# A change to a kernel

A Trainium2 kernel in Tile for eight cores. Each change is traced through the code before it is run; then its result is given, and at the end why.

## The inputs

From the reference program:

~~~python
kernel_name = 'mk_seq_postln_d1_jaxref_r8_1f2560'
_drawn_inputs = setup_float32
def setup_float32(seed: int=0):
    np.random.seed(seed)
    _w = jnp.asarray
    def _L0_attn_setup():
        import jax, jax.numpy as jnp
        import numpy as np
        import math
        NUM_HEADS = 16
        key = jax.random.key(0)
        ks = jax.random.split(key, 5)
        B, S, D = (2, 256, 256)
        scale = 1.0 / math.sqrt(D)
        return {'x': jax.random.normal(ks[0], (B, S, D), dtype=jnp.float32), 'Wq': jax.random.normal(ks[1], (D, D), dtype=jnp.float32) * scale, 'Wk': jax.random.normal(ks[2], (D, D), dtype=jnp.float32) * scale, 'Wv': jax.random.normal(ks[3], (D, D), dtype=jnp.float32) * scale, 'Wp': jax.random.normal(ks[4], (D, D), dtype=jnp.float32) * scale}
    _L0_attn_in = _L0_attn_setup()
    def _L0_ffn_setup():
        import jax, jax.numpy as jnp
        import numpy as np
        H, I, E, K = (256, 96, 8, 2)
        NUM_LOADED = 8
        key = jax.random.key(0)
        ks = jax.random.split(key, 5)
        scale = 0.02
        return {'hidden_states': jax.random.normal(ks[0], (2, 128, H), dtype=jnp.float32), 'router_w': jax.random.normal(ks[1], (E, H), dtype=jnp.float32) * scale, 'gate_w': jax.random.normal(ks[2], (E, I, H), dtype=jnp.float32) * scale, 'up_w': jax.random.normal(ks[3], (E, I, H), dtype=jnp.float32) * scale, 'down_w': jax.random.normal(ks[4], (E, H, I), dtype=jnp.float32) * scale}
    _L0_ffn_in = _L0_ffn_setup()
    _d = {'L0_attn_x': _L0_attn_in['x'], 'L0_attn_Wq': _L0_attn_in['Wq'], 'L0_attn_Wk': _L0_attn_in['Wk'], 'L0_attn_Wv': _L0_attn_in['Wv'], 'L0_attn_Wp': _L0_attn_in['Wp'], 'L0_ffn_router_w': _L0_ffn_in['router_w'], 'L0_ffn_gate_w': _L0_ffn_in['gate_w'], 'L0_ffn_up_w': _L0_ffn_in['up_w'], 'L0_ffn_down_w': _L0_ffn_in['down_w']}
    _x0 = _d['L0_attn_x']
    _d['L0_attn_x'] = jax.random.normal(jax.random.fold_in(jax.random.key(0), 1), (2, 512, 256), dtype=_x0.dtype)
    del _x0
    return _d
def setup_float32(seed=0):
    import zlib
    import numpy as np
    out = dict(_drawn_inputs(seed))
    spreads = {}
    factors = {'L0_ffn_router_w': 8.0,
     'L0_ffn_gate_w': 7.777,
     'L0_ffn_up_w': 7.713,
     'L0_ffn_down_w': 7.692}
    for name, (base, spread) in spreads.items():
        noise = np.random.default_rng([zlib.crc32(name.encode()), seed]).standard_normal(out[name].shape)
        drawn = base * np.exp(spread * noise) if base else spread * noise
        out[name] = jnp.asarray(drawn.astype(out[name].dtype))
    for name, factor in factors.items():
        out[name] = (out[name] * factor).astype(out[name].dtype)
    return out
def setup_inputs():
    return {k: jnp.asarray(v).astype(jnp.bfloat16) for k, v in setup_float32(0).items()}
~~~

## The kernel

This version passes the check below. Lines that stand in the diff are not repeated here, as marked.

~~~python
import concourse.bass as bass
import concourse.tile as tile
from concourse import mybir
from concourse.libnrt import (
    PhysicalAddress,
    get_dma_mask_from_physical,
    logical_to_physical_core_id,
)
# ... lines 9 to 38 stand in the diff
                base = arm.logical - rank
                node = arm.node_id_4
                def addr(r):
                    return PhysicalAddress.from_phys(
                        logical_to_physical_core_id(base + r, node), node_id=node
                    )
                dst = addr(0)
                if rank != 0:
                    m = get_dma_mask_from_physical(arm.pa.phys, dst.phys)
                    cc.remote_dma(
                        every[:, rank, :],
                        y[:],
                        remote_sem=recv,
                        pid=dst.pnc,
                        routing_id=dst.rid,
                        dma_engine_mask=m,
                    )
                else:
                    cc.wait_entry_barrier(synchronizes=[every[:]])
                    n = sum(
                        get_dma_mask_from_physical(addr(r).phys, dst.phys).bit_count()
                        for r in range(1, 8)
                    )
                    cc.wait_inc(recv, n, acquire=[every[:]])
        o0 = out[0, :, :].rearrange("(i j) d -> i j d", j=4)
        o1 = out[1, :, :].rearrange("(i j) d -> i j d", j=4)
# ... lines 65 to 357 stand in the diff
~~~

## The check

Each version is built for the chip and then run in the instruction-level simulator with its race detector on. The run must end, and the outputs must be finite and agree with the reference within bounds. A version can fail by a data race, a semaphore race, a deadlock, NaN or inf, wrong values, a read of memory that it has not written, or a refusal by the build. The simulator fills memory that was never written with NaN and refuses most reads of bytes that still belong to an earlier tile. Tile gives a tile its slot at its first write; tiles of one tag take their slots in the order in which the code first writes them, while other ready work may be reordered; a deadlock over slots is found when the kernel is built.

## Change 1, to the kernel above

~~~diff
--- before.py
+++ after.py
@@ -9,30 +9,32 @@
 BF = mybir.dt.bfloat16
 HF = mybir.dt.float16
 F32 = mybir.dt.float32
+I32 = mybir.dt.int32
+U32 = mybir.dt.uint32
 ALU = mybir.AluOpType
 ACTF = mybir.ActivationFunctionType
+AX = mybir.AxisListType
 EPS = 1e-5
+NEG = -1e30
+SE = (256 * EPS) ** 0.5
+ZLO, ZHI = 1e-30, 1e30
+WARM = 44
 def input_shard_spec():
     return {"L0_attn_x": ("core_a", None, None)}
 def kernel(tc, ins, outs):
     nc = tc.nc
     out = outs[0]
-    x = ins["L0_attn_x"]
-    wq, wk, wv, wp = (ins["L0_attn_W" + c] for c in "qkvp")
-    rw = ins["L0_ffn_router_w"]
-    gw, uw, dw = ins["L0_ffn_gate_w"], ins["L0_ffn_up_w"], ins["L0_ffn_down_w"]
     group = [list(range(8))]
     with (
         tc.sbuf_pool(name="c", bufs=1) as cp,
-        tc.psum_pool(name="ps", bufs=5) as pS,
+        tc.psum_pool(name="ps", bufs=4) as pS,
         tc.psum_pool(name="pt", bufs=2) as pT,
         tc.psum_pool(name="po", bufs=1) as pO,
     ):
         every = cp.tile([128, 8, 256], BF, name="every")
         y = cp.tile([128, 256], BF, name="y")
-        nc.gpsimd.memset(every[:].bitcast(mybir.dt.uint32), 0)
         with tc.collective(replica_groups=group, shared_outs=[every[:]], sems=1) as cc:
-            _body(nc, tc, cp, pS, pT, pO, x, wq, wk, wv, wp, rw, gw, uw, dw, y)
+            Layer(tc, cp, pS, pT, pO, ins, y).run()
             (recv,) = cc.sems
             for arm in tc.SwitchCoreId([mybir.EngineType.Pool]):
                 rank = arm.logical % 8
@@ -65,293 +67,444 @@
         nc.sync.dma_start(out=o0[:, 0, :], in_=y[:])
         nc.scalar.dma_start(out=o1, in_=every[:, 4:8, :])
         nc.sync.dma_start(out=o0[:, 1:4, :], in_=every[:, 1:4, :])
-def _body(nc, tc, cp, pS, pT, pO, x, wq, wk, wv, wp, rw, gw, uw, dw, y):
-    V, A, G, T, SP = nc.vector, nc.scalar, nc.gpsimd, nc.tensor, nc.sync
-    def sb(shape, dt, name):
-        return cp.tile(shape, dt, name=name)
-    xs = sb([128, 4, 256], BF, "xs")
-    SP.dma_start(out=xs[:], in_=x[0, :, :].rearrange("(p j) d -> p j d", j=4))
-    wn = {}
-    for k, w, e in (("k", wk, A), ("q", wq, SP), ("v", wv, A), ("p", wp, SP)):
-        wn[k] = sb([128, 2, 256], BF, "w" + k)
-        e.dma_start(out=wn[k][:], in_=w[:, :].rearrange("(b p) d -> p b d", p=128))
-    gn = sb([128, 6, 256], BF, "gn")
-    un = sb([128, 6, 256], BF, "un")
-    dn = sb([128, 2, 768], BF, "dn")
-    rn = sb([8, 256], BF, "rn")
-    SP.dma_start(
-        out=gn[:], in_=gw[:, :, :].rearrange("e i d -> (e i) d").rearrange("(t p) d -> p t d", p=128)
-    )
-    SP.dma_start(
-        out=un[:], in_=uw[:, :, :].rearrange("e i d -> (e i) d").rearrange("(t p) d -> p t d", p=128)
-    )
-    for hb in range(2):
-        G.dma_start(
-            out=dn[:, hb, :].rearrange("p (e i) -> p e i", e=8),
-            in_=dw[:, hb * 128 : hb * 128 + 128, :].rearrange("e p i -> p e i"),
+class Layer:
+    def __init__(self, tc, cp, pS, pT, pO, ins, y):
+        self.tc, self.nc = tc, tc.nc
+        self.cp, self.pS, self.pT, self.pO = cp, pS, pT, pO
+        self.ins, self.y = ins, y
+    def sb(self, shape, dt, name):
+        return self.cp.tile(shape, dt, name=name)
+    def s_bank(self, name, shape=(128, 512), dt=F32):
+        return self.pS.tile(list(shape), dt, name=name, tag="s")
+    def t_bank(self, name, shape=(128, 1024), dt=BF):
+        return self.pT.tile(list(shape), dt, name=name, tag="t")
+    def run(self):
+        self.load()
+        self.constants()
+        self.project()
+        self.early()
+        self.attention()
+        self.weights()
+        w2, r2, rz = self.rest(self.O, "m")
+        bad = self.check(rz)
+        nc = self.nc
+        flag = nc.values_load(
+            bad[0:1, 0:1],
+            engines=[
+                mybir.EngineType.PE,
+                mybir.EngineType.Activation,
+                mybir.EngineType.DVE,
+                mybir.EngineType.Pool,
+            ],
+            min_val=0,
+            max_val=1,
         )
-    G.dma_start(out=rn[:], in_=rw[:, :])
-    id32 = sb([128, 128], F32, "id32")
-    G.memset(id32[:], 0.0)
-    G.affine_select(
-        out=id32[:], in_=id32[:], compare_op=ALU.not_equal, fill=1.0, base=0,
-        pattern=[[-1, 128]], channel_multiplier=1,
-    )
-    idb = sb([128, 128], BF, "idb")
-    V.tensor_copy(idb[:], id32[:])
-    idh = sb([128, 128], HF, "idh")
-    V.tensor_copy(idh[:], id32[:])
-    cen = sb([128, 2, 256], BF, "cen")
-    G.memset(cen[:], -1.0 / 256)
-    for a in range(2):
-        V.tensor_scalar(
-            out=cen[:, a, a * 128 : a * 128 + 128], in0=id32[:], scalar1=-1.0 / 256, scalar2=None, op0=ALU.add
+        with self.tc.If(flag > 0, preferred_fallthrough_block=False):
+            O = self.attention_true_max()
+            w2b, r2b, _ = self.rest(O, "f")
+            nc.vector.tensor_copy(w2[:], w2b[:])
+            nc.vector.tensor_copy(r2[:], r2b[:])
+        nc.vector.tensor_scalar(out=self.y[:], in0=w2[:, 0:256], scalar1=r2[:], scalar2=None, op0=ALU.mult)
+    def load(self):
+        nc, sb, ins = self.nc, self.sb, self.ins
+        V, A, G, SP = nc.vector, nc.scalar, nc.gpsimd, nc.sync
+        x = ins["L0_attn_x"][0, :, :].rearrange("(p j) d -> p j d", j=4)
+        self.xs = [sb([128, 2, 256], BF, f"xs{i}") for i in range(2)]
+        SP.dma_start(out=self.xs[0][:], in_=x[:, 0:2, :])
+        A.dma_start(out=self.xs[1][:], in_=x[:, 2:4, :])
+        self.wn = {}
+        for k, e in (("k", SP), ("q", A), ("v", SP), ("p", SP)):
+            self.wn[k] = sb([128, 2, 256], BF, "w" + k)
+            e.dma_start(out=self.wn[k][:], in_=ins["L0_attn_W" + k][:, :].rearrange("(b p) d -> p b d", p=128))
+        self.gn = sb([128, 6, 256], BF, "gn")
+        self.un = sb([128, 6, 256], BF, "un")
+        self.dn = sb([128, 2, 768], BF, "dn")
+        self.rn = sb([8, 256], BF, "rn")
+        for t, k in ((self.gn, "gate"), (self.un, "up")):
+            SP.dma_start(
+                out=t[:],
+                in_=ins[f"L0_ffn_{k}_w"][:, :, :].rearrange("e i d -> (e i) d").rearrange("(t p) d -> p t d", p=128),
+            )
+    def constants(self):
+        nc, sb = self.nc, self.sb
+        V, A, G = nc.vector, nc.scalar, nc.gpsimd
+        idb = self.idb = sb([128, 128], BF, "idb")
+        G.memset(idb[:].bitcast(U32), 0)
+        G.affine_select(
+            out=idb[:], in_=idb[:], compare_op=ALU.not_equal, fill=1.0, base=0,
+            pattern=[[-1, 128]], channel_multiplier=1,
         )
-    M0 = sb([128, 32, 4], F32, "M0")
-    G.memset(M0[:], 1.0)
-    for jj in range(4):
-        sl = M0[32 * jj : 32 * jj + 32].rearrange("p a b -> p (a b)")
-        G.affine_select(
-            out=sl, in_=sl, compare_op=ALU.is_ge, fill=0.0, base=-jj, pattern=[[1, 128]], channel_multiplier=-4
+        G.dma_start(out=self.rn[:], in_=self.ins["L0_ffn_router_w"][:, :])
+        nm0 = sb([128, 32, 4], F32, "nm0")
+        G.memset(nm0[:], 0.0)
+        for jj in range(4):
+            sl = nm0[32 * jj : 32 * jj + 32].rearrange("p a b -> p (a b)")
+            G.affine_select(
+                out=sl, in_=sl, compare_op=ALU.is_ge, fill=NEG, base=-jj, pattern=[[1, 128]], channel_multiplier=-4
+            )
+        dw = self.ins["L0_ffn_down_w"]
+        for hb in range(2):
+            G.dma_start(
+                out=self.dn[:, hb, :].rearrange("p (e i) -> p e i", e=8),
+                in_=dw[:, hb * 128 : hb * 128 + 128, :].rearrange("e p i -> p e i"),
+            )
+        self.Vs = sb([128, 4, 16, 17], HF, "Vs")
+        G.memset(self.Vs[:, :, :, 16:17], 1.0)
+        self.PT = []
+        for kt in range(4):
+            self.PT.append(sb([128, 16, 128], BF, f"PT{kt}"))
+            if kt:
+                G.memset(self.PT[kt][:].bitcast(U32)[:, :, 0 : 16 * kt], 0)
+        self.one = sb([128, 1], F32, "one")
+        G.memset(self.one[:], 1.0)
+        self.ones = sb([1, 128], F32, "ones")
+        G.memset(self.ones[:], 1.0)
+        self.se = sb([1, 1], F32, "se")
+        G.memset(self.se[:], SE)
+        self.mh = sb([128, 1], F32, "mh")
+        G.memset(self.mh[:], -0.5)
+        idh = self.idh = sb([128, 128], HF, "idh")
+        V.tensor_copy(idh[:], idb[:])
+        cen = self.cen = sb([128, 2, 256], BF, "cen")
+        V.memset(cen[:], -1.0 / 256)
+        for a in range(2):
+            V.tensor_scalar(
+                out=cen[:, a, a * 128 : a * 128 + 128], in0=idb[:], scalar1=-1.0 / 256, scalar2=None, op0=ALU.add
+            )
+        pm = self.pm = sb([128, 2], F32, "pm")
+        V.reduce_sum(out=pm[:], in_=idb[:].rearrange("p (a r e) -> p r a e", r=2, e=16), axis=AX.XY)
+        self.jv = nc.vector.partition_id() % 4
+        nm = self.nm = sb([128, 32], BF, "nm")
+        V.tensor_copy(nm[:].unsqueeze(2), nm0[:, :, bass.ds(self.jv, 1)])
+        ab = self.ab = sb([128, 1], F32, "ab")
+    def project(self):
+        nc, sb, idb = self.nc, self.sb, self.idb
+        V, A, G, T = nc.vector, nc.scalar, nc.gpsimd, nc.tensor
+        self.O = [self.pO.tile([128, 512], F32, name=f"O{c}", tag=f"o{c}") for c in range(2)]
+        with self.tc.high_priority(offset=-100000):
+            for i in range(WARM):
+                T.matmul(self.O[1][:, 256:384], idb[:], idb[:], start=True, stop=True, skip_group_check=True)
+        xp = [self.t_bank(f"xp{c}", (128, 4, 128)) for c in range(2)]
+        for j in range(4):
+            for c in range(2):
+                T.transpose(xp[c][:, j, :], self.xs[j // 2][:, j % 2, c * 128 : c * 128 + 128], idb[:])
+        xT = [sb([128, 4, 4, 32], BF, f"xT{c}") for c in range(2)]
+        xq = self.xq = [sb([128, 4, 32], BF, f"xq{c}") for c in range(2)]
+        for c in range(2):
+            (A.copy if c else V.tensor_copy)(
+                xT[c][:].rearrange("p k j q -> p j k q"), xp[c][:].rearrange("p j (k q) -> p j k q", k=4)
+            )
+        for c in range(2):
+            V.tensor_copy(xq[c][:].unsqueeze(2), xT[c][:, :, bass.ds(self.jv, 1), :])
+        xTf = [t[:].rearrange("p k j q -> p (k j q)") for t in xT]
+        xqf = self.xqf = [t[:].rearrange("p k q -> p (k q)") for t in xq]
+        def wtrans(k, eng):
+            ps = self.s_bank("w" + k, (128, 2, 256), BF)
+            for db in range(2):
+                for eb in range(2):
+                    T.transpose(
+                        ps[:, db, eb * 128 : eb * 128 + 128], self.wn[k][:, eb, db * 128 : db * 128 + 128], idb[:]
+                    )
+            t = sb([128, 2, 256], BF, f"W{k}T")
+            eng(t[:], ps[:])
+            return t
+        WkT = wtrans("k", V.tensor_copy)
+        WqT = wtrans("q", A.copy)
+        K0, K1 = self.K0, self.K1 = sb([128, 2, 128], HF, "K0"), sb([128, 2, 384], HF, "K1")
+        ps = self.s_bank("k0", (128, 2, 128))
+        for c in range(2):
+            for db in range(2):
+                T.matmul(ps[:, c, :], WkT[:, db, c * 128 : c * 128 + 128], xTf[db][:, 0:128], start=db == 0, stop=db == 1)
+        A.copy(K0[:], ps[:])
+        Qb = self.Qb = sb([128, 2, 2, 128], HF, "Qb")
+        for par in range(2):
+            ps = self.s_bank(f"q{par}", (128, 2, 128))
+            for c in range(2):
+                for db in range(2):
+                    T.matmul(ps[:, c, :], WqT[:, db, c * 128 : c * 128 + 128], xqf[db], start=db == 0, stop=db == 1)
+            if par:
+                A.mul(Qb[:, :, par, :], ps[:], self.pm[:, par : par + 1])
+            else:
+                V.tensor_scalar(
+                    out=Qb[:, :, par, :], in0=ps[:], scalar1=self.pm[:, par : par + 1], scalar2=None, op0=ALU.mult
+                )
+        for c in range(2):
+            ps = self.t_bank(f"k1{c}", (128, 384), F32)
+            for db in range(2):
+                T.matmul(ps[:], WkT[:, db, c * 128 : c * 128 + 128], xTf[db][:, 128:512], start=db == 0, stop=db == 1)
+            V.tensor_copy(K1[:, c, :], ps[:])
+        WvT = wtrans("v", V.tensor_copy)
+        for k2 in range(2):
+            ps = self.t_bank(f"v{k2}", (128, 512), F32)
+            for kk in range(2):
+                kt = 2 * k2 + kk
+                for db in range(2):
+                    T.matmul(
+                        ps[:, kk * 256 : kk * 256 + 256], xTf[db][:, kt * 128 : kt * 128 + 128], WvT[:, db, :],
+                        start=db == 0, stop=db == 1,
+                    )
+            V.tensor_copy(
+                self.Vs[:, 2 * k2 : 2 * k2 + 2, :, 0:16].rearrange("p k h e -> p (k h) e"),
+                ps[:].rearrange("p (k e) -> p k e", e=16),
+            )
+    def early(self):
+        pass
+    def scores(self, out, s, c, kt, qs, **kw):
+        rows = slice(32 * s, 32 * s + 32)
+        k = self.K0[rows, c, :] if kt == 0 else self.K1[rows, c, kt * 128 - 128 : kt * 128]
+        self.nc.tensor.matmul(out, k, self.Qb[rows, c, :, qs], **kw)
+    def attention(self):
+        nc = self.nc
+        V, A, G, T = nc.vector, nc.scalar, nc.gpsimd, nc.tensor
+        PT, Vs, O = self.PT, self.Vs, self.O
+        first = [True, True]
+        def unit(c, hf, kts):
+            ps = self.s_bank(f"s{c}{hf}{kts[0]}")
+            off = 0
+            views = []
+            st = True
+            for kt in kts:
+                nq = 128 - 32 * kt
+                v = ps[:, off : off + 4 * nq].rearrange("p (s r q) -> p s r q", s=2, r=2)
+                for s in range(2):
+                    self.scores(
+                        v[:, s], 2 * hf + s, c, kt, slice(32 * kt, 128), start=st, stop=False, skip_group_check=True
+                    )
+                    st = False
+                views.append((kt, nq, v))
+                off += 4 * nq
+            for kt, nq, v in views:
+                T.matmul(
+                    v[:, :, :, 0:32].rearrange("p s r q -> p (s r) q"), self.idb[:],
+                    self.nm[:].unsqueeze(1).broadcast_to([128, 4, 32]), start=False, stop=True, skip_group_check=True,
+                )
+            for kt, nq, v in views:
+                h0 = 8 * c + 4 * hf
+                A.activation(
+                    PT[kt][:, h0 : h0 + 4, 32 * kt : 128], v.rearrange("p s r q -> p (s r) q"), ACTF.Exp, scale=0.25
+                )
+            for kt, nq, v in views:
+                for h in range(8 * c + 4 * hf, 8 * c + 4 * hf + 4):
+                    g = h % 8
+                    T.matmul(
+                        O[c][:, 17 * g : 17 * g + 17], PT[kt][:, h, :], Vs[:, kt, h, :], start=first[c], stop=kt == 3,
+                        skip_group_check=True,
+                    )
+                    first[c] = False
+        for c in range(2):
+            for kts in ((0,), (1,), (2, 3)):
+                for hf in range(2):
+                    unit(c, hf, kts)
+        A.activation(self.ab[:], self.one[:], ACTF.Silu)
+    def weights(self):
+        nc, sb, idb, cen = self.nc, self.sb, self.idb, self.cen
+        V, A, G, T = nc.vector, nc.scalar, nc.gpsimd, nc.tensor
+        wp = self.wn["p"]
+        rt = self.t_bank("rt", (128, 2, 8))
+        for db in range(2):
+            T.transpose(rt[:, db, :], self.rn[:, db * 128 : db * 128 + 128], idb[0:8, 0:8])
+        rT = sb([128, 2, 8], BF, "rT")
+        V.tensor_copy(rT[:], rt[:])
+        rp = self.t_bank("rp", (128, 2, 8), F32)
+        for db in range(2):
+            for a in range(2):
+                T.matmul(rp[:, db, :], cen[:, a, db * 128 : db * 128 + 128], rT[:, a, :], start=a == 0, stop=a == 1)
+        RT = self.RT = [sb([128, 2, 8], BF, f"RT{i}") for i in range(2)]
+        V.tensor_copy(RT[0][:], rp[:])
+        V.tensor_tensor(out=RT[1][:], in0=rp[:], in1=RT[0][:], op=ALU.subtract)
+        pr = self.t_bank("pr", (128, 2, 8), F32)
+        for db in range(2):
+            n = 0
+            for a in range(2):
+                for i in range(2):
+                    T.matmul(
+                        pr[:, db, :], wp[:, a, db * 128 : db * 128 + 128], RT[i][:, a, :], start=n == 0, stop=n == 3
+                    )
+                    n += 1
+        PR = self.PR = [sb([128, 2, 8], HF, f"PR{i}") for i in range(2)]
+        V.tensor_copy(PR[0][:], pr[:])
+        V.tensor_tensor(out=PR[1][:], in0=pr[:], in1=PR[0][:], op=ALU.subtract)
+        WpT = self.WpT = sb([128, 2, 256], HF, "WpT")
+        ps = self.t_bank("wpc", (128, 512), F32)
+        for db in range(2):
+            for a in range(2):
+                T.matmul(
+                    ps[:, db * 256 : db * 256 + 256], wp[:, a, db * 128 : db * 128 + 128], cen[:, a, :],
+                    start=a == 0, stop=a == 1,
+                )
+        V.tensor_copy(WpT[:].rearrange("p d e -> p (d e)"), ps[:])
+        gT = self.gT = sb([128, 2, 768], BF, "gT")
+        uT = self.uT = sb([128, 2, 768], BF, "uT")
+        for nat, dst in ((self.gn, gT), (self.un, uT)):
+            for db in range(2):
+                w = self.t_bank("gu")
+                for t in range(6):
+                    T.transpose(w[:, t * 128 : t * 128 + 128], nat[:, t, db * 128 : db * 128 + 128], idb[:])
+                V.tensor_copy(dst[:, db, :], w[:, 0:768])
+        dT = self.dT = sb([128, 6, 256], BF, "dT")
+        for j2 in range(3):
+            ps = self.t_bank("dps", (128, 512), F32)
+            for jj in range(2):
+                j = 2 * j2 + jj
+                for hb in range(2):
+                    T.matmul(
+                        ps[:, jj * 256 : jj * 256 + 256], self.dn[:, hb, j * 128 : j * 128 + 128], cen[:, hb, :],
+                        start=hb == 0, stop=hb == 1,
+                    )
+            A.copy(dT[:, 2 * j2 : 2 * j2 + 2, :].rearrange("p j d -> p (j d)"), ps[:])
+    def rest(self, O, p):
+        nc, idb, cen, xqf = self.nc, self.idb, self.cen, self.xqf
+        sb = lambda shape, dt, name: self.sb(shape, dt, p + name)
+        V, A, G, T = nc.vector, nc.scalar, nc.gpsimd, nc.tensor
+        WpT, RT, PR = self.WpT, self.RT, self.PR
+        rz = sb([128, 16, 1], F32, "rz")
+        on = [sb([128, 8, 16], HF, f"on{c}") for c in range(2)]
+        oT = [sb([128, 128], HF, f"oT{c}") for c in range(2)]
+        for c in range(2):
+            Ov = O[c][:, 0:136].rearrange("p (h e) -> p h e", e=17)
+            V.reciprocal(rz[:, 8 * c : 8 * c + 8], Ov[:, :, 16:17])
+            V.tensor_tensor(
+                out=on[c][:], in0=Ov[:, :, 0:16], in1=rz[:, 8 * c : 8 * c + 8].broadcast_to([128, 8, 16]), op=ALU.mult
+            )
+            ops = self.t_bank(f"{p}ops{c}", (128, 128), HF)
+            T.transpose(ops[:], on[c][:].rearrange("p h e -> p (h e)"), self.idh[:])
+            V.tensor_copy(oT[c][:], ops[:])
+        zt = [self.s_bank(f"{p}zt{b}", (128, 128)) for b in range(2)]
+        ap = self.s_bank(p + "ap", (128, 257))
+        L = self.t_bank(p + "L", (128, 8), F32)
+        for b in range(2):
+            for a in range(2):
+                T.matmul(zt[b][:], cen[:, a, b * 128 : b * 128 + 128], xqf[a], start=a == 0, stop=False)
+        for a in range(2):
+            T.matmul(ap[:, 0:256], xqf[a], cen[:, a, :], start=a == 0, stop=False, skip_group_check=True)
+        T.matmul(ap[:, 256:257], self.ones[:], self.se[:], start=False, stop=False, skip_group_check=True)
+        for a in range(2):
+            for i in range(2):
+                T.matmul(L[:], xqf[a], RT[i][:, a, :], start=a + i == 0, stop=False)
+        for c in range(2):
+            for b in range(2):
+                T.matmul(zt[b][:], WpT[:, c, b * 128 : b * 128 + 128], oT[c][:], start=False, stop=c == 1)
+            T.matmul(ap[:, 0:256], oT[c][:], WpT[:, c, :], start=False, stop=c == 1, skip_group_check=True)
+            for i in range(2):
+                T.matmul(L[:], oT[c][:], PR[i][:, c, :], start=False, stop=c + i == 2)
+        zT = [sb([128, 128], BF, f"zT{b}") for b in range(2)]
+        V.tensor_copy(zT[0][:], zt[0][:])
+        A.copy(zT[1][:], zt[1][:])
+        junk = sb([128, 257], F32, "junk")
+        var = sb([128, 1], F32, "var")
+        A.activation(junk[:], ap[:], ACTF.Square, scale=1.0 / 16, accum_out=var[:])
+        r = sb([128, 1], F32, "r")
+        G.tensor_tensor(out=r[:], in0=var[:], in1=self.mh[:], op=ALU.pow)
+        m8 = sb([128, 8], F32, "m8")
+        V.max(out=m8[:], in_=L[:])
+        nb = sb([128, 1], F32, "nb")
+        V.tensor_scalar(out=nb[:], in0=m8[:, 0:1], scalar1=m8[:, 1:2], scalar2=-0.5, op0=ALU.add, op1=ALU.mult)
+        dL = sb([128, 8], F32, "dL")
+        V.tensor_scalar(out=dL[:], in0=L[:], scalar1=nb[:], scalar2=None, op0=ALU.add)
+        mk0 = sb([128, 8], F32, "mk0")
+        V.tensor_scalar(out=mk0[:], in0=L[:], scalar1=m8[:, 1:2], scalar2=0.5, op0=ALU.is_ge, op1=ALU.mult)
+        th = sb([128, 8], F32, "th")
+        A.activation(th[:], dL[:], ACTF.Tanh, scale=r[:])
+        mk = sb([128, 8], F32, "mk")
+        V.tensor_scalar(out=mk[:], in0=mk0[:], scalar1=r[:], scalar2=None, op0=ALU.mult)
+        rc = sb([128, 8, 1], BF, "rc")
+        V.scalar_tensor_tensor(
+            out=rc[:].rearrange("p e o -> p (e o)"), in0=th[:], scalar=1.0, in1=mk[:], op0=ALU.add, op1=ALU.mult
         )
-    jv = nc.vector.partition_id() % 4
-    mask = sb([128, 32], BF, "mask")
-    V.tensor_copy(mask[:].unsqueeze(2), M0[:, :, bass.ds(jv, 1)])
-    PT = []
-    for kt in range(4):
-        PT.append(sb([128, 16, 128], BF, f"PT{kt}"))
-        if kt:
-            G.memset(PT[kt][:, :, 0 : 32 * kt], 0.0)
-    Vs = sb([128, 4, 16, 17], HF, "Vs")
-    G.memset(Vs[:, :, :, 16:17], 1.0)
-    WqT = sb([128, 2, 2, 256], BF, "WqT")
-    G.memset(WqT[:], 0.0)
-    def wide(name):
-        return pT.tile([128, 1024], BF, name="tr_" + name, tag="t")
-    xp = wide("x")
-    xpv = xp[:].rearrange("p (c j q) -> p c j q", c=2, j=4)
-    for c in range(2):
-        for j in range(4):
-            T.transpose(xpv[:, c, j, :], xs[:, j, c * 128 : c * 128 + 128], idb[:])
-    xT = sb([128, 2, 4, 4, 32], BF, "xT")
-    for c in range(2):
+        zr = sb([128, 256], F32, "zr")
+        fp = self.s_bank(p + "fp", (128, 256))
+        sg = [sb([128, 384], BF, f"sg{f}") for f in range(2)]
+        su = [sb([128, 4, 96], BF, f"su{f}") for f in range(2)]
+        hs = [sb([128, 4, 96], BF, f"h{f}") for f in range(2)]
+        hT = [sb([128, 3, 128], BF, f"hT{f}") for f in range(2)]
+        gp, up = [None] * 2, [None] * 2
+        for f in range(2):
+            sl = slice(384 * f, 384 * f + 384)
+            gp[f] = self.s_bank(f"{p}g{f}", (128, 384))
+            up[f] = self.s_bank(f"{p}u{f}", (128, 384)) if f == 0 else self.t_bank(f"{p}u{f}", (128, 384), F32)
+            for ps, w in ((gp[f], self.gT), (up[f], self.uT)):
+                for b in range(2):
+                    T.matmul(ps[:], zT[b][:], w[:, b, sl], start=b == 0, stop=b == 1)
+            A.activation(sg[f][:], gp[f][:], ACTF.Silu, scale=r[:])
+            V.tensor_tensor(
+                out=su[f][:].rearrange("p e i -> p (e i)"), in0=up[f][:], in1=sg[f][:], op=ALU.mult
+            )
+        A.mul(zr[:], ap[:, 0:256], r[:])
+        for f in range(2):
+            (V if f else G).tensor_tensor(
+                out=hs[f][:], in0=su[f][:], in1=rc[:, 4 * f : 4 * f + 4].broadcast_to([128, 4, 96]), op=ALU.mult
+            )
+            hp = self.t_bank(f"{p}hp{f}", (128, 3, 128))
+            hf = hs[f][:].rearrange("p e i -> p (e i)")
+            for t in range(3):
+                T.transpose(hp[:, t, :], hf[:, t * 128 : t * 128 + 128], idb[:])
+            (V.tensor_copy if f else A.copy)(hT[f][:], hp[:])
+        for t in range(6):
+            T.matmul(fp[:], hT[t // 3][:, t % 3, :], self.dT[:, t, :], start=t == 0, stop=t == 5)
+        w2 = sb([128, 257], F32, "w2")
+        G.memset(w2[:, 256:257], SE)
+        V.tensor_tensor(out=w2[:, 0:256], in0=fp[:], in1=zr[:], op=ALU.add)
+        var2 = sb([128, 1], F32, "var2")
+        A.activation(junk[:], w2[:], ACTF.Square, scale=1.0 / 16, accum_out=var2[:])
+        r2 = sb([128, 1], F32, "r2")
+        G.tensor_tensor(out=r2[:], in0=var2[:], in1=self.mh[:], op=ALU.pow)
+        return w2, r2, rz
+    def check(self, rz):
+        nc, sb = self.nc, self.sb
+        V, G, T = nc.vector, nc.gpsimd, nc.tensor
+        rzf = rz[:].rearrange("p h o -> p (h o)")
+        ge = sb([128, 16], F32, "ge")
+        G.tensor_scalar(out=ge[:], in0=rzf, scalar1=ZLO, scalar2=None, op0=ALU.is_ge)
+        le = sb([128, 16], F32, "le")
+        G.tensor_scalar(out=le[:], in0=rzf, scalar1=ZHI, scalar2=None, op0=ALU.is_le)
+        ok = sb([128, 16], F32, "ok")
+        G.tensor_tensor(out=ok[:], in0=ge[:], in1=le[:], op=ALU.mult)
+        n = self.t_bank("n", (1, 16), F32)
+        T.matmul(n[:], self.one[:], ok[:], start=True, stop=True)
+        mn = sb([1, 1], F32, "mn")
+        V.tensor_reduce(out=mn[:], in_=n[:], axis=AX.X, op=ALU.min)
+        bad = sb([1, 1], I32, "bad")
+        V.tensor_scalar(out=bad[:], in0=mn[:], scalar1=127.5, scalar2=None, op0=ALU.is_lt)
+        return bad
+    def attention_true_max(self):
+        nc, sb, idb = self.nc, self.sb, self.idb
+        V, A, G, T = nc.vector, nc.scalar, nc.gpsimd, nc.tensor
+        nb = sb([128, 8, 128], F32, "nb8")
+        G.memset(nb[:], 0.0)
+        for b in range(2):
+            G.affine_select(
+                out=nb[:, 4 * b : 4 * b + 4, :], in_=nb[:, 4 * b : 4 * b + 4, :], compare_op=ALU.is_ge, fill=NEG, base=-b,
+                pattern=[[0, 4], [-1, 128]], channel_multiplier=1,
+            )
+        nmq = sb([128, 4, 4, 32], F32, "nmq")
         V.tensor_copy(
-            xT[:, c].rearrange("p k j q -> p j k q"),
-            xpv[:, c].rearrange("p j (k q) -> p j k q", k=4),
+            nmq[:].rearrange("p k j q -> p j k q"),
+            nb[:, bass.ds(3 - self.jv, 4), :].rearrange("p j (k q) -> p j k q", k=4),
         )
-    xq = sb([128, 2, 128], BF, "xq")
-    V.tensor_copy(xq[:].unsqueeze(2), xpv[:, :, bass.ds(jv, 1), :])
-    xTf = xT[:].rearrange("p c k j q -> p c (k j q)")
-    def wtrans(k):
-        ps = wide(k)
-        v = ps[:, 0:512].rearrange("p (d e) -> p d e", d=2)
-        for db in range(2):
-            for eb in range(2):
-                T.transpose(
-                    v[:, db, eb * 128 : eb * 128 + 128], wn[k][:, eb, db * 128 : db * 128 + 128], idb[:]
+        O = [self.pO.tile([128, 512], F32, name=f"fO{c}", tag=f"o{c}") for c in range(2)]
+        for h in range(16):
+            c, s, r = h // 8, (h % 8) // 2, h % 2
+            ps = self.s_bank("fs")
+            rows = slice(32 * s, 32 * s + 32)
+            q = self.Qb[rows, c, r, :]
+            T.matmul(ps[:, 0:128], q, self.K0[rows, c, :], start=True, stop=True, skip_group_check=True)
+            T.matmul(ps[:, 128:512], q, self.K1[rows, c, :], start=False, stop=True, skip_group_check=True)
+            sm = sb([128, 512], F32, f"fsm{h}")
+            V.tensor_tensor(out=sm[:], in0=ps[:], in1=nmq[:].rearrange("p k j q -> p (k j q)"), op=ALU.add)
+            mx = sb([128, 1], F32, f"fmx{h}")
+            V.reduce_max(out=mx[:], in_=sm[:], axis=AX.X)
+            V.tensor_scalar(out=mx[:], in0=mx[:], scalar1=-0.25, scalar2=None, op0=ALU.mult)
+            P = sb([128, 512], BF, f"fP{h}")
+            A.activation(P[:], sm[:], ACTF.Exp, bias=mx[:], scale=0.25)
+            pp = self.t_bank("fp", (128, 4, 128))
+            for kt in range(4):
+                T.transpose(pp[:, kt, :], P[:, kt * 128 : kt * 128 + 128], idb[:])
+            pt = sb([128, 4, 128], BF, f"fpt{h}")
+            V.tensor_copy(pt[:], pp[:])
+            g = h % 8
+            for kt in range(4):
+                T.matmul(
+                    O[c][:, 17 * g : 17 * g + 17], pt[:, kt, :], self.Vs[:, kt, h, :], start=g + kt == 0, stop=kt == 3,
+                    skip_group_check=True,
                 )
-        return v
-    kp = wtrans("k")
-    WkT = sb([128, 2, 256], BF, "WkT")
-    A.copy(WkT[:], kp)
-    qp = wtrans("q")
-    for par in range(2):
-        f = lambda ap: ap.rearrange("p d (h r e) -> p d h r e", r=2, e=16)[:, :, :, par, :]
-        for db in range(2):
-            V.tensor_copy(f(WqT[:, :, par, :])[:, db], f(qp)[:, db])
-    vp = wtrans("v")
-    WvT = sb([128, 2, 256], BF, "WvT")
-    A.copy(WvT[:], vp)
-    KT = sb([128, 2, 512], HF, "KT")
-    for c in range(2):
-        ps = pS.tile([128, 512], F32, name=f"kps{c}", tag="s")
-        for db in range(2):
-            T.matmul(ps[:], WkT[:, db, c * 128 : c * 128 + 128], xTf[:, db, :], start=db == 0, stop=db == 1)
-        (V.tensor_copy if c else A.copy)(KT[:, c, :], ps[:])
-    Qb = sb([128, 2, 2, 128], HF, "Qb")
-    ps = pS.tile([128, 512], F32, name="qps", tag="s")
-    for c in range(2):
-        for par in range(2):
-            o = ps[:].rearrange("p (c r q) -> p c r q", c=2, r=2)[:, c, par, :]
-            for db in range(2):
-                T.matmul(o, WqT[:, db, par, c * 128 : c * 128 + 128], xq[:, db, :], start=db == 0, stop=db == 1)
-    V.tensor_copy(Qb[:].rearrange("p c r q -> p (c r q)"), ps[:])
-    for k2 in range(2):
-        ps = pS.tile([128, 512], F32, name=f"vps{k2}", tag="s")
-        for kk in range(2):
-            kt = 2 * k2 + kk
-            for db in range(2):
-                T.matmul(
-                    ps[:, kk * 256 : kk * 256 + 256], xTf[:, db, kt * 128 : kt * 128 + 128], WvT[:, db, :],
-                    start=db == 0, stop=db == 1,
-                )
-        (V.tensor_copy if k2 else A.copy)(
-            Vs[:, 2 * k2 : 2 * k2 + 2, :, 0:16].rearrange("p k h e -> p (k h) e"),
-            ps[:].rearrange("p (k e) -> p k e", e=16),
-        )
-    xi = sb([128, 256], F32, "xi")
-    V.tensor_copy(xi[:].unsqueeze(1), xs[:, bass.ds(jv, 1), :])
-    xm = sb([128, 1], F32, "xm")
-    V.reduce_sum(out=xm[:], in_=xi[:], axis=mybir.AxisListType.X)
-    V.tensor_scalar(out=xm[:], in0=xm[:], scalar1=-1.0 / 256, scalar2=None, op0=ALU.mult)
-    xc = sb([128, 256], F32, "xc")
-    V.tensor_scalar(out=xc[:], in0=xi[:], scalar1=xm[:], scalar2=None, op0=ALU.add)
-    O = pO.tile([128, 16, 17], F32, name="O", tag="o")
-    first = True
-    def unit(s, kts):
-        nonlocal first
-        n = sum(4 * (128 - 32 * kt) for kt in kts)
-        ps = pS.tile([128, 512], F32, name=f"s{s}_{kts[0]}", tag="s")
-        off = 0
-        views = []
-        for kt in kts:
-            nq = 128 - 32 * kt
-            v = ps[:, off : off + 4 * nq].rearrange("p (c r q) -> p c r q", c=2, r=2)
-            for c in range(2):
-                T.matmul(
-                    v[:, c], KT[32 * s : 32 * s + 32, c, kt * 128 : kt * 128 + 128],
-                    Qb[32 * s : 32 * s + 32, c, :, 32 * kt : 128], start=True, stop=True,
-                )
-            views.append((kt, nq, v))
-            off += 4 * nq
-        for kt, nq, v in views:
-            pt = PT[kt][:].rearrange("p (c g r) q -> p c g r q", c=2, r=2)[:, :, s]
-            A.activation(pt[:, :, :, 32 * kt : 128], v, ACTF.Exp, scale=0.25)
-            dg = pt[:, :, :, 32 * kt : 32 * kt + 32]
-            V.tensor_tensor(
-                out=dg, in0=dg, in1=mask[:].unsqueeze(1).unsqueeze(1).broadcast_to([128, 2, 2, 32]), op=ALU.mult
-            )
-        for kt, nq, v in views:
-            for c in range(2):
-                for r in range(2):
-                    h = 8 * c + 2 * s + r
-                    T.matmul(
-                        O[:, h, :], PT[kt][:, h, :], Vs[:, kt, h, :], start=first, stop=kt == 3,
-                        skip_group_check=True,
-                    )
-                    first = False
-    for s in range(4):
-        unit(s, (0,))
-    for s in range(4):
-        unit(s, (1,))
-    for s in range(4):
-        unit(s, (2, 3))
-    WpT = sb([128, 2, 256], HF, "WpT")
-    ps = pT.tile([128, 512], F32, name="wpc", tag="t")
-    for db in range(2):
-        for a in range(2):
-            T.matmul(
-                ps[:, db * 256 : db * 256 + 256], wn["p"][:, a, db * 128 : db * 128 + 128], cen[:, a, :],
-                start=a == 0, stop=a == 1,
-            )
-    V.tensor_copy(WpT[:].rearrange("p d e -> p (d e)"), ps[:])
-    gT = sb([128, 2, 768], BF, "gT")
-    uT = sb([128, 2, 768], BF, "uT")
-    for nat, dst in ((gn, gT), (un, uT)):
-        for db in range(2):
-            w = wide("gu")
-            for t in range(6):
-                T.transpose(w[:, t * 128 : t * 128 + 128], nat[:, t, db * 128 : db * 128 + 128], idb[:])
-            V.tensor_copy(dst[:, db, :], w[:, 0:768])
-    dT = sb([128, 6, 256], BF, "dT")
-    for j2 in range(3):
-        ps = pT.tile([128, 512], F32, name="dps", tag="t")
-        for jj in range(2):
-            j = 2 * j2 + jj
-            for hb in range(2):
-                T.matmul(
-                    ps[:, jj * 256 : jj * 256 + 256], dn[:, hb, j * 128 : j * 128 + 128], cen[:, hb, :],
-                    start=hb == 0, stop=hb == 1,
-                )
-        V.tensor_copy(dT[:, 2 * j2 : 2 * j2 + 2, :].rearrange("p j d -> p (j d)"), ps[:])
-    rT = sb([128, 2, 8], F32, "rT")
-    w = wide("r")
-    for db in range(2):
-        T.transpose(w[:, db * 8 : db * 8 + 8], rn[:, db * 128 : db * 128 + 128], idb[0:8, 0:8])
-    V.tensor_copy(rT[:].rearrange("p d e -> p (d e)"), w[:, 0:16])
-    rz = sb([128, 16, 1], F32, "rz")
-    V.reciprocal(rz[:], O[:, :, 16:17])
-    on = sb([128, 16, 16], HF, "on")
-    V.tensor_tensor(out=on[:], in0=O[:, :, 0:16], in1=rz[:].broadcast_to([128, 16, 16]), op=ALU.mult)
-    ops = pT.tile([128, 2, 128], HF, name="ops", tag="t")
-    onf = on[:].rearrange("p h e -> p (h e)")
-    for db in range(2):
-        T.transpose(ops[:, db, :], onf[:, db * 128 : db * 128 + 128], idh[:])
-    oT = sb([128, 2, 128], HF, "oT")
-    V.tensor_copy(oT[:], ops[:])
-    ap = pS.tile([128, 256], F32, name="ap", tag="s")
-    for db in range(2):
-        T.matmul(ap[:], oT[:, db, :], WpT[:, db, :], start=db == 0, stop=db == 1)
-    SE = (256 * EPS) ** 0.5
-    z = sb([128, 257], F32, "z")
-    G.memset(z[:, 256:257], SE)
-    w2 = sb([128, 257], F32, "w2")
-    G.memset(w2[:, 256:257], SE)
-    mh = sb([128, 1], F32, "mh")
-    G.memset(mh[:], -0.5)
-    V.tensor_tensor(out=z[:, 0:256], in0=ap[:], in1=xc[:], op=ALU.add)
-    zs = pT.tile([128, 2, 128], F32, name="zs", tag="t")
-    for db in range(2):
-        T.transpose(zs[:, db, :], z[:, db * 128 : db * 128 + 128], id32[:])
-    junk = sb([128, 257], F32, "junk")
-    var = sb([128, 1], F32, "var")
-    A.activation(junk[:], z[:], ACTF.Square, scale=1.0 / 16, accum_out=var[:])
-    zT32 = sb([128, 2, 128], F32, "zT32")
-    zTb = sb([128, 2, 128], BF, "zTb")
-    V.tensor_copy(zT32[:], zs[:])
-    A.copy(zTb[:], zs[:])
-    r = sb([128, 1], F32, "r")
-    G.tensor_tensor(out=r[:], in0=var[:], in1=mh[:], op=ALU.pow)
-    hr = sb([128, 1], F32, "hr")
-    V.tensor_scalar(out=hr[:], in0=r[:], scalar1=0.5, scalar2=None, op0=ALU.mult)
-    L = pO.tile([128, 8], F32, name="L", tag="o")
-    for db in range(2):
-        T.matmul(L[:], zT32[:, db, :], rT[:, db, :], start=db == 0, stop=db == 1)
-    m8 = sb([128, 8], F32, "m8")
-    V.max(out=m8[:], in_=L[:])
-    nb = sb([128, 1], F32, "nb")
-    V.tensor_scalar(out=nb[:], in0=m8[:, 0:1], scalar1=m8[:, 1:2], scalar2=-0.5, op0=ALU.add, op1=ALU.mult)
-    dL = sb([128, 8], F32, "dL")
-    V.tensor_scalar(out=dL[:], in0=L[:], scalar1=nb[:], scalar2=None, op0=ALU.add)
-    mk = sb([128, 8], F32, "mk")
-    V.tensor_scalar(out=mk[:], in0=L[:], scalar1=m8[:, 1:2], scalar2=hr[:], op0=ALU.is_ge, op1=ALU.mult)
-    th = sb([128, 8], F32, "th")
-    A.activation(th[:], dL[:], ACTF.Tanh, scale=r[:])
-    rc = sb([128, 8, 1], BF, "rc")
-    V.scalar_tensor_tensor(
-        out=rc[:].rearrange("p e o -> p (e o)"), in0=th[:], scalar=1.0, in1=mk[:], op0=ALU.add, op1=ALU.mult
-    )
-    h = sb([128, 8, 96], BF, "h")
-    hf = h[:].rearrange("p e i -> p (e i)")
-    sg = sb([128, 768], BF, "sg")
-    su = sb([128, 8, 96], BF, "su")
-    suf = su[:].rearrange("p e i -> p (e i)")
-    for f in range(2):
-        sl = slice(384 * f, 384 * f + 384)
-        gp = pS.tile([128, 384], F32, name=f"gp{f}", tag="s")
-        for db in range(2):
-            T.matmul(gp[:], zTb[:, db, :], gT[:, db, sl], start=db == 0, stop=db == 1)
-        up = pS.tile([128, 384], F32, name=f"up{f}", tag="s")
-        for db in range(2):
-            T.matmul(up[:], zTb[:, db, :], uT[:, db, sl], start=db == 0, stop=db == 1)
-        A.activation(sg[:, sl], gp[:], ACTF.Silu, scale=r[:])
-        V.tensor_tensor(out=suf[:, sl], in0=up[:], in1=sg[:, sl], op=ALU.mult)
-    hp = pT.tile([128, 6, 128], BF, name="hp", tag="t")
-    hT = sb([128, 6, 128], BF, "hT")
-    for f in range(2):
-        es = slice(4 * f, 4 * f + 4)
-        V.tensor_tensor(out=h[:, es], in0=su[:, es], in1=rc[:, es].broadcast_to([128, 4, 96]), op=ALU.mult)
-        for t in range(3 * f, 3 * f + 3):
-            T.transpose(hp[:, t, :], hf[:, t * 128 : t * 128 + 128], idb[:])
-        (V.tensor_copy if f else A.copy)(hT[:, 3 * f : 3 * f + 3, :], hp[:, 3 * f : 3 * f + 3, :])
-    fp = pS.tile([128, 256], F32, name="fp", tag="s")
-    for t in range(6):
-        T.matmul(fp[:], hT[:, t, :], dT[:, t, :], start=t == 0, stop=t == 5)
-    V.scalar_tensor_tensor(
-        out=w2[:, 0:256], in0=z[:, 0:256], scalar=r[:], in1=fp[:], op0=ALU.mult, op1=ALU.add
-    )
-    var2 = sb([128, 1], F32, "var2")
-    A.activation(junk[:], w2[:], ACTF.Square, scale=1.0 / 16, accum_out=var2[:])
-    r2 = sb([128, 1], F32, "r2")
-    G.tensor_tensor(out=r2[:], in0=var2[:], in1=mh[:], op=ALU.pow)
-    V.tensor_scalar(out=y[:], in0=w2[:, 0:256], scalar1=r2[:], scalar2=None, op0=ALU.mult)
+        return O
~~~

### Trace

1. The hunks in order.
- Header: constants `NEG`, `SE`, `ZLO`, `ZHI`, `WARM`. Pool `ps` goes from 5 to 4 buffers; `pt` stays at 2; `po` gets tags `o0` and `o1`. The `memset` of `every` is removed.
- `run`/`load`/`constants`: inputs are reloaded in new pieces; `nm0`/`nm` replaces the 0/1 mask by 0/-1e30; new `pm`, `mh`, `se`, `ones`.
- `project`: 44 warm-up matmuls into `O[1]`; K, Q and V in `s` and `t` banks.
- `attention`: the units are regrouped to (c, hf, kts), and the mask is added by a matmul.
- `weights`, `rest`: centring folded into the weights, and `ap`, `L`, `zt` accumulate over several sources.
- `check`, `values_load`, `If`, `attention_true_max`: a guarded second path.

2. Do the banks fit? Tag `s` has 4, `t` has 2, `o0` and `o1` one each: 4 + 2 + 1 + 1 = 8 banks of 2 KiB. `ap` is 257 fp32 = 1028 bytes and `gu` is 1024 bf16 = 2048 bytes, so each lies in one bank. The sum is exactly 8.

3. Can the slots deadlock in `rest`? First writes on `s` run zt0, zt1, ap, g0, u0, g1, fp. The tile `fp` is named early, but its slot comes at its first write, after the transposes. u0 needs zt0 free (`V.tensor_copy(zT[0][:], zt[0][:])`) and g1 needs zt1 free. `fp` can use a slot of g0 or u0 once read, or of `ap` after `A.mul(zr...)`. On `t` the order is ops0, ops1, L, u1, hp0, hp1, n. L waits for the copy to `oT[0]`, u1 for `oT[1]`, and hp0 for L's readers `V.max`, `dL`, `mk0`, none of which needs hp0. No cycle appears.

4. Do the warm-up matmuls disturb `O[1]`? They write columns 256 to 383 with `start=True`. The unit matmuls write columns 0 to 135, the first with `start=first[c]`, which clears the bits of the bank. Only 0:136 is read. This closes.

5. Are the accumulation flags of a unit right? For kts=(2,3): kt=2 has nq=64, so columns 0 to 255; kt=3 has nq=32, so columns 256 to 383. Only the first score matmul has `start=True`. The others find cleared bits and overwrite disjoint columns. The mask matmul then adds on set bits at `v[:, :, :, 0:32]`. By the PSUM page of the Trainium skill, this is the permitted form for groups that share a bank, so the values are right as long as the writes are ordered.

6. Are those writes ordered in hardware? `scores` takes `rows = slice(32 * s, 32 * s + 32)` and is called with `2 * hf + s`.
- Unit (0, 0, (0,)): first matmul rows 0:32, columns 0:255 of the bank; second rows 32:64, columns 256:511 of the same bank. Both write 128 partitions, thus all four quadrants.
- A middle unit (0, 1, (1,)): rows 64:96, then 96:128, into columns 0:191 and 192:383 of one bank.
- The last (1, 1, (2, 3)): rows 64, 96, 64, 96, with four writes into one bank.

So K is 32 and adjacent matmuls lie in different row tiles of the array. The old unit held a single `s` per bank and looped over `c`, so only one row tile wrote any bank. The new one mixes two.

7. Does anything separate the two writes? Both are TensorE instructions in one queue, with no instruction of another engine between them and no wait. The PSUM page of the Trainium skill states that different row tiles may not access one bank at the same time, and that writes of two row tiles of one tiling mode into one bank and quadrant raise `PSUM_COLLISION` at four or more fp32 columns per matmul. The narrowest here is 64 columns. The tensor page says that packed row tiles run concurrently, starting about 4 ns apart. Matmuls do complete in program order, but that does not stop their streams from overlapping. Same-engine queue order is all that the printed lines give. This holds for all twelve units.

8. Who writes `every` on cores other than rank 0? The removed `memset` was the only local write. Rank 0 receives slots 1 to 7 by `remote_dma` and waits with `cc.wait_inc(recv, n, acquire=[every[:]])`. The output DMAs `in_=every[:, 4:8, :]` and `in_=every[:, 1:4, :]` stand outside the switch, so ranks 1 to 7 send bytes that no printed line wrote on them. That is a read of never-written memory. It comes at the very end, long after attention.

9. Is the fallback sound? `values_load` covers PE, Activation, DVE and Pool, and the `If` body uses only those. Names carry prefix `f` and do not meet `fP{h}`, `fsm{h}` or `fpt{h}`. In `attention_true_max` each `fs` bank is written by two matmuls on the same `rows`, so one row tile only. `w2` and `r2` are whole before the block.

10. Are the other new operands legal and written? GpSimd instructions touch `rz`, `var`, `su`, `rc` and `ok`, all in SBUF. `PT[kt]` has its low 32·kt columns zeroed through a uint32 view of 16·kt words. `ap[:, 256:257]` is written without start after the bank was cleared, so it takes SE. These close.

11. Weighing. The row-tile overlap in every attention unit is met first, and would show on every schedule because the two matmuls are neighbours in the code with nothing to hold the second. The unwritten `every` on ranks 1 to 7 comes later. The forecast is a conflict on a PSUM bank between two TensorE writes; the remaining doubt is whether the race detector models row tiles.

Verdict before the run: it fails with a data race (chance of passing: 30 in 100).

### Result

The version failed with a data race.

~~~text
concourse.bass_interp.WorkerRaceCondition: Worker process crashed during simulation: 1 (exit code 1), 2 (exit code 1), 3 (exit code 1), 4 (exit code 1), 5 (exit code 1), 6 (exit code 1), 7 (exit code 1), 8 (exit code 1)
Worker 1 raised bass_rust.PsumBankConflict: PSUM bank conflict (core 0): PE WRITE(s000_307) and the earlier PE WRITE(s000_307) both use PSUM bank 2, partitions 0-31, and nothing orders them: the earlier instruction is PE instruction #92 and engine PE is only synchronized with PE instructions through #74. PSUM collision: two Tensor Engine matmuls from different row tiles (stationary operands at SBUF partitions 0 and 32, tiling mode 32x128) write the same PSUM bank quadrant (partitions 0-127 and 0-127) without ordering. The PE array runs different row tiles of one tiling mode concurrently; on tr [cut]
Prior Instruction I-308 :  PE Matmult wait:S[Activation_88]>=5 out=[dt.float32@s000_307_set:[[512, 128], [1, 256]]] in=[dt.float16@Qb_267_set:[[512, 32], [1, 256]], dt.float16@K0_259_set:[[256, 32], [1, 128]]] start_tensor_calc=True stop_tensor_calc=False tile_size=(32, 128) tile_position=(0, 0) ldweights=False  layer=timed_kernel
Current Instruction I-309 :  PE Matmult out=[dt.float32@s000_307_set+256:[[512, 128], [1, 256]]] in=[dt.float16@Qb_267_set+16384:[[512, 32], [1, 256]], dt.float16@K0_259_set+8192:[[256, 32], [1, 128]]] start_tensor_calc=False stop_tensor_calc=False tile_size=(32, 128) tile_position=(32, 0) ldweights=False  layer=timed_kernel
Prior Instruction Traceback:
File "kernel.py", line 37, in kernel
Layer(tc, cp, pS, pT, pO, ins, y).run()
File "kernel.py", line 86, in run
self.attention()
File "kernel.py", line 297, in attention
unit(c, hf, kts)
File "kernel.py", line 270, in
~~~

## Trying a fix

Steps 6 and 7 found it: instructions I-308 and I-309, row tiles at partitions 0 and 32, write `s000_307` in bank 2 unordered. A repair can give each score bank one `s`; splitting units by `s` does so in all printed units. The message is cut after "on tr".

~~~diff
--- before.py
+++ after.py
@@ -259,6 +259,6 @@
         PT, Vs, O = self.PT, self.Vs, self.O
         first = [True, True]
-        def unit(c, hf, kts):
-            ps = self.s_bank(f"s{c}{hf}{kts[0]}")
+        def unit(c, s, kts):
+            ps = self.s_bank(f"s{c}{s}{kts[0]}")
             off = 0
             views = []
@@ -266,24 +266,19 @@
             for kt in kts:
                 nq = 128 - 32 * kt
-                v = ps[:, off : off + 4 * nq].rearrange("p (s r q) -> p s r q", s=2, r=2)
-                for s in range(2):
-                    self.scores(
-                        v[:, s], 2 * hf + s, c, kt, slice(32 * kt, 128), start=st, stop=False, skip_group_check=True
-                    )
-                    st = False
+                v = ps[:, off : off + 2 * nq].rearrange("p (r q) -> p r q", r=2)
+                self.scores(v, s, c, kt, slice(32 * kt, 128), start=st, stop=False, skip_group_check=True)
+                st = False
                 views.append((kt, nq, v))
-                off += 4 * nq
+                off += 2 * nq
             for kt, nq, v in views:
                 T.matmul(
-                    v[:, :, :, 0:32].rearrange("p s r q -> p (s r) q"), self.idb[:],
-                    self.nm[:].unsqueeze(1).broadcast_to([128, 4, 32]), start=False, stop=True, skip_group_check=True,
+                    v[:, :, 0:32], self.idb[:],
+                    self.nm[:].unsqueeze(1).broadcast_to([128, 2, 32]), start=False, stop=True, skip_group_check=True,
                 )
             for kt, nq, v in views:
-                h0 = 8 * c + 4 * hf
-                A.activation(
-                    PT[kt][:, h0 : h0 + 4, 32 * kt : 128], v.rearrange("p s r q -> p (s r) q"), ACTF.Exp, scale=0.25
-                )
+                h0 = 8 * c + 2 * s
+                A.activation(PT[kt][:, h0 : h0 + 2, 32 * kt : 128], v, ACTF.Exp, scale=0.25)
             for kt, nq, v in views:
-                for h in range(8 * c + 4 * hf, 8 * c + 4 * hf + 4):
+                for h in range(8 * c + 2 * s, 8 * c + 2 * s + 2):
                     g = h % 8
                     T.matmul(
@@ -293,7 +288,7 @@
                     first[c] = False
         for c in range(2):
-            for kts in ((0,), (1,), (2, 3)):
-                for hf in range(2):
-                    unit(c, hf, kts)
+            for kts in ((0, 1), (2, 3)):
+                for s in range(4):
+                    unit(c, s, kts)
         A.activation(self.ab[:], self.one[:], ACTF.Silu)
     def weights(self):
~~~

Each of sixteen units now writes its bank from one 32-row tile; reuse waits for the Exp readers. The widest unit takes 256 + 192 = 448 of 512 columns, and heads 8c+2s and 8c+2s+1 are each covered once per kt. The 128-row mask matmul is in another tiling mode, which the message's wording exempts. The main remaining risk is step 8: `every` is still unwritten on ranks 1 to 7. Chance of passing: 62 in 100.

The patched version read memory that it had not written, or went out of bounds.

~~~text
concourse.bass_interp.WorkerFailure: Worker process crashed during simulation: 3 (exit code 1), 5 (exit code 1)
Worker 3 raised RuntimeError: Attempt to read data for sbuf tensor every_106 (id: 6) accessed memory that's uninitialized
(The other workers' errors are in this exception's `raised`, and on stderr.)
~~~

### A second try, on top of the first

The first fault is gone: no bank conflict is reported, and one that it hid now shows, found by step 8. Worker 3 reads `every_106` in SBUF before anything wrote it; workers 3 and 5 exited. In the `rank != 0` arm a core only sends `y[:]` to `dst = addr(0)`; nobody writes that core's own `every`. After the switch every core still runs the output DMAs with `in_=every[:, 4:8, :]` and `in_=every[:, 1:4, :]`. Change 1 set this off by removing the `memset` of `every`, the only local write. A repair can give all ranks defined bytes before those reads. Restoring that line before `tc.collective` does so, and keeps the zeroing ahead of the collective's opening, so it cannot meet the arriving slots.

~~~diff
--- before.py
+++ after.py
@@ -34,4 +34,5 @@
         every = cp.tile([128, 8, 256], BF, name="every")
         y = cp.tile([128, 256], BF, name="y")
+        nc.gpsimd.memset(every[:].bitcast(U32), 0)
         with tc.collective(replica_groups=group, shared_outs=[every[:]], sems=1) as cc:
             Layer(tc, cp, pS, pT, pO, ins, y).run()
~~~

The memset covers all 8 slots, so both output DMAs read written bytes on every rank. The passing kernel had the same line at the same place, with the same entry barrier and `wait_inc`, so no new race is likely and no space is added. What remains is a fault after the output reads, or wrong values from the regrouped heads or the folded centring, which no run has compared yet. Chance of passing: 88 in 100.

The patched version passed the check.

The pass confirms that one `s` per score bank and the restored memset suffice together; the memset was never run alone, and the patched version was not run on a chip. Both faults are cured. Given up are the four-head units, 32 Exp activations now standing for 16, and the memset's removal. On ranks 1 to 7 the memset gives the output DMAs defined zeros, not results. Output DMAs from `every` on rank 0 alone would also remove the read, but they would leave parts of the other ranks' outputs unwritten, and no run tried them.

## Why change 1 failed

The rule that decides the first fault is on the Trainium skill's PSUM page: writes from different row tiles of one tiling mode to one bank and quadrant collide when nothing keeps them apart in time, and disjoint columns do not help. On the chip it reports error 1004 from four fp32 columns up. The former `unit(s, kts)` held one `s` per bank. The second rule is the check's own: a core's SBUF bytes must be written, by that core or by a peer, before an output DMA reads them, and a send into rank 0 writes nothing on the sender. The former memset protected that read.

The trace in hindsight. The forecast was right, and its cause is the reported one. Steps 6 and 7 decided it.

Step 8 says "The removed `memset` was the only local write" and forecasts a read of never-written memory. The first try's run bears this out on its own: with the attention banks repaired, the read of `every` was refused. The patched version, which writes it again, passed.

Step 11's "remaining doubt is whether the race detector models row tiles" is settled: the message states the tiling mode.

Step 1 lists `mh` among the new tiles, but the former kernel already had `mh = sb([128, 1], F32, "mh")`. Step 9's "Names carry prefix `f`" holds for the tiles of the second `rest`; `nb8` and `nmq` in `attention_true_max` have no such prefix. Nothing later rests on either point.

To carry over. When matmuls with a contraction of 64 rows or fewer are regrouped, list for each PSUM bank the start partitions of the stationary operands that write it; two different row tiles of one tiling mode in one bank and quadrant need an ordering that TensorE's queue does not give. Before a fill is removed, check on every rank who else writes the bytes that the rank reads.
